# A change to a kernel

A Trainium2 kernel in raw Bass. Each change is traced through the code before it is run; then its result is given, and at the end why.

## The inputs

The reference program's inputs, by name, type and shape:

~~~text
L0_attn_x: float32 [32, 256, 128]
L0_attn_w_qkv: float32 [384, 128]
L0_attn_b_qkv: float32 [384]
L0_attn_w1_write: float32 [64, 128]
L0_attn_w2_write: float32 [64, 128]
L0_attn_w1_read: float32 [64, 128]
L0_attn_w2_read: float32 [64, 128]
L0_attn_w_out: float32 [128, 128]
L0_attn_b_out: float32 [128]
L0_attn_decay_logits: float32 [16]
L0_attn_bias_scale: float32 [16]
L0_ffn_Wg: float32 [128, 8]
L0_ffn_W1: float32 [8, 128, 256]
L0_ffn_W2: float32 [8, 128, 256]
L0_ffn_W3: float32 [8, 256, 128]
L0_c: float32 [32, 128]
L0_wmod: float32 [128, 768]
~~~

## The kernel

This version passes the check below. Parts that the changes do not touch are left out, as marked.

~~~python
import concourse.bass as bass
from concourse import mybir
from contextlib import ExitStack
fp32 = mybir.dt.float32
f32r = mybir.dt.float32r
bf16 = mybir.dt.bfloat16
i32 = mybir.dt.int32
u32 = mybir.dt.uint32
ALU = mybir.AluOpType
ACT = mybir.ActivationFunctionType
AX = mybir.AxisListType
P = 128
NB, T, D = 32, 256, 128
H, DH, PD = 16, 8, 4
NT = T // P
E, HF = 8, 256
NF = 4
NV = DH + 6 + 6
GR = 64
SCALE = float(DH) ** -0.5
EPS = 1e-5
MASK = -1e30
class Signal:
    def __init__(self, sem, per):
        self.sem, self.per = sem, per
def wait(eng, signal, batch, k=None):
    value = batch * signal.per + (signal.per if k is None else k)
    if not isinstance(value, int) or value > 0:
        eng.wait_ge(signal.sem, value)
def settle(eng, settled):
    eng.sem_inc(settled, 1)
JOBS = [
    (0, "k3", 0, 0), (0, "q3", 0, 1),
    (1, "norm", 2, 0), (1, "head1", -1, 1), (1, "line0", 2, 0),
    (2, "k0", 1, 1), (2, "q0", 1, 0), (2, "line1", 2, 1),
    (3, "max1", 0, 0), (3, "attnT", -1, 1), (3, "norm2", -2, 0),
    (4, "k1", 1, 1), (4, "q1", 1, 0), (4, "route", -2, 1),
    (5, "head0", 0, 0), (5, "out", -1, 1), (5, "qkv0", 2, 0),
    (6, "k2", 1, 1), (6, "q2", 1, 0), (6, "res", -1, 1),
    (7, "max0", 1, 0), (7, "qkv1", 2, 1),
]
SPLITS = (1, 2, 4, 5)
BANK = {name: bank for _, name, _, bank in JOBS}
def span(start, count):
    return slice(start, start + count) if isinstance(start, int) else bass.ds(start, count)
def one(batch):
    return span(batch, 1)
def live(batch):
    return not isinstance(batch, int) or 0 <= batch < NB
def before(n, b):
    bank, m = JOBS[n][3], n
    while True:
        m -= 1
        if m < 0:
            m, b = len(JOBS) - 1, b - 1
        if JOBS[m][3] == bank and live(b + JOBS[m][2]):
            return JOBS[m][1], b + JOBS[m][2]
        if isinstance(b, int) and b < -3:
            return None
def iterations(engine, body):
    for b in (-2, -1, 0, 1):
        body(b, b % 2)
    with engine.Fori(1, NB // 2 - 1) as i:
        body(i * 2, 0)
        body(i * 2 + 1, 1)
    for b in (NB - 2, NB - 1, NB, NB + 1):
        body(b, b % 2)
def pair_heads(p):
    g = p % 2
    return g, [(4 * (p // 2) + g + 2 * n, 2 * (p // 2) + n) for n in range(2)]
def build(nc, x, w_qkv, b_qkv, w1_write, w2_write, w1_read, w2_read, w_out, b_out,
          decay_logits, bias_scale, Wg, W1, W2, W3, c, wmod, out):
    with ExitStack() as whole:
        def sb(stack, name, shape, dt=fp32):
            return stack.enter_context(nc.sbuf_tensor(name, shape, dt))
        def sem(name):
            return whole.enter_context(nc.semaphore(name))
        def signal(name, per=1):
            return Signal(sem(name), per)
        x_all = sb(whole, "x_all", [P, NB * NT * D])
        h2_all = sb(whole, "h2_all", [P, NB * T])
        route_w = sb(whole, "route_w", [P, NB * NT * E])
        mod = sb(whole, "mod", [P, 6, NB])
        ident = sb(whole, "ident", [P, P])
        ones = sb(whole, "ones", [P, P])
        attention = whole.enter_context(ExitStack())
        a = lambda name, shape, dt=fp32: sb(attention, name, shape, dt)
        w_proj = a("w_proj", [P, 640])
        w_outT = a("w_outT", [P, P])
        bias_qkv = a("bias_qkv", [P, 3 * D])
        gate_bias = a("gate_bias", [P, NB])
        wg_sb = a("wg_sb", [P, E])
        identb = a("identb", [P, P], bf16)
        identr = a("identr", [P, P], f32r)
        causal = a("causal", [P, P], bf16)
        decay = a("decay", [P, H, P])
        decay_q = a("decay_q", [P, H])
        decay_k = a("decay_k", [P, H])
        bscale = a("bscale", [P, H])
        pick = a("pick", [P, 8, P], f32r)
        keep_f = a("keep_f", [P, 1])
        keep_i = a("keep_i", [P, 1])
        iota8 = a("iota8", [P, E])
        neg_half = a("neg_half", [P, 2 * NT * H])
        setup(nc, ExitStack(), sem, sb, locals())
        attend(nc, whole, attention, sb, sem, signal, locals())
        attention.close()
        experts(nc, whole, sb, sem, signal, locals())
def setup(nc, stack, sem, sb, v):
    x, mod, ident, ones = v["x"], v["mod"], v["ident"], v["ones"]
    w_proj, decay = v["w_proj"], v["decay"]
    with stack:
        s = lambda name, shape, dt=fp32: sb(stack, name, shape, dt)
        wq_raw = s("wq_raw", [P, 3, D])
        wl_raw = s("wl_raw", [PD * H, 4, D])
        wo_raw = s("wo_raw", [P, D])
        c_raw = s("c_raw", [NB, D])
        wmod_sb = s("wmod_sb", [P, 6 * D])
        bout = s("bout", [P, 1])
        logit = s("logit", [P, H])
        az = s("az", [P, H]); ez = s("ez", [P, H]); lz = s("lz", [P, H]); lam = s("lam", [P, H]); lam2 = s("lam2", [P, H])
        silu_c = s("silu_c", [P, NB])
        dist_i = s("dist_i", [P, P], i32); dist = s("dist", [P, P])
        col_i = s("col_i", [P, 1], i32); col = s("col", [P, 1]); rcol = s("rcol", [P, 1])
        e_i = s("e_i", [P, E], i32)
        mask0 = s("mask0", [P, P]); mask1 = s("mask1", [P, P])
        pick0 = s("pick0", [P, 8, P]); pick1 = s("pick1", [P, 8, P])
        kf = [s(f"kf{n}", [P, 1]) for n in range(7)]
        ga_abs = s("ga_abs", [P, 2, NB]); ga_sign = s("ga_sign", [P, 2, NB]); ga_two = s("ga_two", [P, 2, NB])
        tA = stack.enter_context(nc.psum_tensor("tA", [P, 512], fp32))
        tB = stack.enter_context(nc.psum_tensor("tB", [P, 512], fp32))
        tC = stack.enter_context(nc.psum_tensor("tC", [P, 512], fp32))
        ld_w, ld_c, ld_v, ld_x, ld_d = (sem(n) for n in ("ld_w", "ld_c", "ld_v", "ld_x", "ld_d"))
        pool_step, ident_ok, dist_ok, cols_ok = (sem(n) for n in ("pool_step", "ident_ok", "dist_ok", "cols_ok"))
        wT_ok, cT_ok, silu_ok, mod_ok, modded = (sem(n) for n in ("wT_ok", "cT_ok", "silu_ok", "mod_ok", "modded"))
        az_ok, ln_ok, lam_ok, arg_ok, exp_ok = (sem(n) for n in ("az_ok", "ln_ok", "lam_ok", "arg_ok", "exp_ok"))
        dve_step, act_step, setup_done = sem("dve_step"), sem("act_step"), sem("setup_done")
        xd = x.rearrange("b (t p) d -> p (b t) d", p=P)
        with nc.Block() as block:
            @block.sync
            def _(sp):
                sp.dma_start(wq_raw[:], v["w_qkv"].rearrange("(m p) d -> p m d", p=P)).then_inc(ld_w, 16)
                for n, w in enumerate(("w2_write", "w1_read", "w2_read", "w1_write")):
                    sp.dma_start(wl_raw[:, n, :], v[w]).then_inc(ld_w, 16)
                sp.dma_start(wo_raw[:], v["w_out"]).then_inc(ld_w, 16)
                for n in range(8):
                    k = NB * NT // 8
                    sp.dma_start(v["x_all"][:, n * k * D:(n + 1) * k * D].rearrange("p (n d) -> p n d", d=D), xd[:, n * k:(n + 1) * k, :]).then_inc(ld_x, 16)
                sp.wait_ge(ld_x, 128)
            @block.gpsimd
            def _(pool):
                n = [0]
                def step(ins):
                    ins.then_inc(pool_step, 1)
                    n[0] += 1
                    pool.wait_ge(pool_step, n[0])
                step(nc.gpsimd.memset(ident[:], 0.0))
                nc.gpsimd.affine_select(out=ident[:], in_=ident[:], compare_op=ALU.not_equal, fill=1.0, base=0,
                                        pattern=[[-1, P]], channel_multiplier=1).then_inc(ident_ok, 1)
                step(nc.gpsimd.iota(dist_i[:], pattern=[[1, P]], base=0, channel_multiplier=-1))
                nc.gpsimd.tensor_scalar(dist[:], dist_i[:], 0.0, None, ALU.max).then_inc(dist_ok, 1)
                step(nc.gpsimd.iota(col_i[:], pattern=[[0, 1]], base=0, channel_multiplier=1))
                step(nc.gpsimd.tensor_copy(col[:], col_i[:]))
                nc.gpsimd.tensor_scalar(rcol[:], col[:], -1.0, float(P), ALU.mult, ALU.add).then_inc(cols_ok, 1)
                step(nc.gpsimd.iota(e_i[:], pattern=[[1, E]], base=0, channel_multiplier=0))
                nc.gpsimd.tensor_copy(v["iota8"][:], e_i[:])
# ... lines 167 to 194 left out
            def _(pe):
                pe.wait_ge(ident_ok, 1)
                pe.wait_ge(ld_c, 16 * 2)
                nc.tensor.transpose(tC[:, 256:256 + NB], c_raw[:], ident[0:NB, 0:NB]).then_inc(cT_ok, 1)
                pe.wait_ge(ld_w, 16 * 6)
                for m in range(3):
# ... lines 201 to 206 left out
                for m in range(6):
                    last = nc.tensor.matmul(tC[:, m * NB:(m + 1) * NB], wmod_sb[:, m * D:(m + 1) * D], silu_c[:],
                                            start=True, stop=True)
                last.then_inc(mod_ok, 1)
            @block.scalar
            def _(act):
# ... lines 213 to 219 left out
                act.wait_ge(cT_ok, 1)
                nc.scalar.activation(silu_c[:], tC[:, 256:256 + NB], ACT.Silu).then_inc(silu_ok, 1)
                act.wait_ge(az_ok, 1)
                nc.scalar.activation(ez[:], az[:], ACT.Exp, scale=-1.0).then_inc(act_step, 1)
# ... lines 224 to 231 left out
            def _(dve):
                n = [0]
                def step(ins):
                    ins.then_inc(dve_step, 1)
                    n[0] += 1
                    dve.wait_ge(dve_step, n[0])
# ... lines 238 to 261 left out
                dve.wait_ge(mod_ok, 1)
                step(nc.vector.tensor_copy(mod[:], tC[:, 0:6 * NB].rearrange("p (m b) -> p m b", b=NB)))
                for m in (1, 4):
                    nc.vector.tensor_scalar(mod[:, m, :], mod[:, m, :], 1.0, None, ALU.add)
# ... lines 266 to 273 left out
def attend(nc, whole, stack, sb, sem, signal, v):
# ... lines 275 to 277 left out
    with stack.enter_context(ExitStack()):
        a = lambda name, shape, dt=fp32: sb(stack, name, shape, dt)
        KT = [a(f"KT{n}", [P, 8, T], f32r) for n in range(2)]
        QF = [a(f"QF{n}", [P, 8, T], f32r) for n in range(2)]
        QI = [a(f"QI{n}", [P, 8, T], f32r) for n in range(2)]
        VP = [a(f"VP{n}", [P, NT, H, 32]) for n in range(2)]
# ... lines 284 to 303 left out
        hT = a("hT", [P, T + 1])
        mtok = [a(f"mtok{n}", [P, NT, P], f32r) for n in range(2)]
        MT = [a(f"MT{n}", [P, 3 * P], f32r) for n in range(2)]
        tt = [a(f"tt{n}", [P, 2, NT, P]) for n in range(2)]
        PT = [a(f"PT{n}", [P, 2, 3 * P]) for n in range(2)]
# ... lines 309 to 317 left out
        ps = lambda name, shape: stack.enter_context(nc.psum_tensor(name, shape, fp32))
# ... lines 319 to 323 left out
        ready = {j: signal("ready_" + j) for _, j, _, _ in JOBS}
        used = {j: signal("used_" + j) for _, j, _, _ in JOBS}
        zeroed, dve_settled, pool_settled = sem("zeroed"), sem("dve_settled"), sem("pool_settled")
        init = sem("init")
        stats, var, rstd, normed = signal("stats", 2), signal("var"), signal("rstd"), signal("normed")
        stats2, var2, rstd2, normed2 = signal("stats2", 2), signal("var2"), signal("rstd2"), signal("normed2")
        eps1, eps2, centred, centred2 = (signal(n) for n in ("eps1", "eps2", "centred", "centred2"))
        prods, crossed, squares, sums = signal("prods"), signal("crossed"), signal("squares"), signal("sums")
        clamped, halved, guessed = signal("clamped"), signal("halved"), signal("guessed")
        newton_step, rscaled = signal("newton_step", 12), signal("rscaled")
        values, decayed = signal("values"), signal("decayed")
        packed = signal("packed", 2 * NF)
        v_done, h2_kept = signal("v_done"), signal("h2_kept")
        hi_done = signal("hi_done", 2 * NF)
        pre_ready, maxed = signal("pre_ready", 8), signal("maxed", 8)
        inc_ready, weighed = signal("inc_ready", 8), signal("weighed", 8)
        sc_ready, added, exped, pv_ready = (signal(n, 8) for n in ("sc_ready", "added", "exped", "pv_ready"))
        head_out = signal("head_out", 2)
        recip = signal("recip", 2)
        route_step, hot_done = signal("route_step", 4), signal("hot_done")
        gapped, gap_exp, probs, chosen, routed = (signal(n) for n in ("gapped", "gap_exp", "probs", "chosen", "routed"))
        def split_views(k, par, f):
            return (vals[k][par][:, f, :, :, :].rearrange("p t h c -> p (t h) c"),
                    packs[k][:, f, :, :, 0:3 * NV].rearrange("p t h (c v) -> p (t h) c v", c=3))
        with nc.Block() as block:
            @block.tensor
            def _(pe):
                def diagonal(bank_pair, n):
                    return bank_pair[:, n, :].rearrange("p (t k) -> p t k", t=2)[:, :, 0:P]
                def incidences(b, par, p):
                    g, heads = pair_heads(p)
                    rows = slice(GR * g, GR * g + GR)
                    if p % 2 == 0:
                        wait(pe, used[f"q{p // 2}"], b)
                    wait(pe, weighed, b, p)
                    for n, (h, j) in enumerate(heads):
                        for t in range(NT):
                            blk = slice(t * P, (t + 1) * P)
                            last = nc.tensor.matmul(inc[:, n, t, :], KT[par][rows, j, blk], QI[par][rows, j, blk],
                                                    start=True, stop=True)
                    last.then_inc(inc_ready.sem, 1)
                def scores(b, par, p):
                    g, heads = pair_heads(p)
                    rows = slice(GR * g, GR * g + GR)
                    wait(pe, exped, b, p)
                    if p % 4 == 0:
                        wait(pe, used["max0" if p < 4 else "max1"], b)
                    for n, (h, j) in enumerate(heads):
                        nc.tensor.matmul(sc[:, n, 0:T], KT[par][rows, j, 0:P], QF[par][rows, j, :],
                                         start=True, stop=False)
                        nc.tensor.matmul(sc[:, n, T:3 * P], KT[par][rows, j, P:T], QF[par][rows, j, P:T],
                                         start=False, stop=False)
                        nc.tensor.matmul(diagonal(sc, n), causal[:], identb[:].unsqueeze(1).broadcast_to([P, 2, P]),
                                         start=False, stop=False)
                        last = nc.tensor.matmul(sc[:, n, 0:3 * P], pick[rows, h % 8, :], MT[p // 4][rows, :],
                                                start=False, stop=True)
                    last.then_inc(sc_ready.sem, 1)
                def prescores(b, par, p):
                    g, heads = pair_heads(p)
                    rows = slice(GR * g, GR * g + GR)
                    if p % 2 == 0:
                        wait(pe, used[f"k{p // 2}"], b)
                        wait(pe, used[f"q{p // 2}"], b)
                    wait(pe, maxed, b, p)
                    for n, (h, j) in enumerate(heads):
                        nc.tensor.matmul(pre[:, n, 0:P], QF[par][rows, j, 0:P], KT[par][rows, j, 0:P],
                                         start=True, stop=False)
                        nc.tensor.matmul(pre[:, n, P:3 * P], QF[par][rows, j, P:T], KT[par][rows, j, :],
                                         start=False, stop=False)
                        last = nc.tensor.matmul(diagonal(pre, n), identb[:],
                                                causal[:].unsqueeze(1).broadcast_to([P, 2, P]), start=False, stop=True)
                    last.then_inc(pre_ready.sem, 1)
                def values_out(b, par, p):
                    g, heads = pair_heads(p)
                    if p == 0:
                        wait(pe, v_done, b)
                    if p % 4 == 0:
                        wait(pe, head_out, b, p // 4)
                    wait(pe, exped, b, p + 1)
                    for n, (h, j) in enumerate(heads):
                        rows = slice(32 * (h % 4), 32 * (h % 4) + 32)
                        quad = (p % 4) // 2
                        nc.tensor.matmul(pv[rows, quad, :], VP[par][:, 0, h, :], PT[p % 2][:, n, 0:T],
                                         start=True, stop=False)
                        last = nc.tensor.matmul(pv[rows, quad, P:T], VP[par][:, 1, h, :], PT[p % 2][:, n, T:T + P],
                                                start=False, stop=True)
                    last.then_inc(pv_ready.sem, 1)
                def job(n, b, par):
                    _, name, off, bk = JOBS[n]
                    jb = b + off
                    if (was := before(n, b)) is not None:
                        wait(pe, used[was[0]], was[1])
                    B = bank[bk]
                    if name == "norm":
                        wait(pe, normed, jb)
                        for t in range(NT):
                            last = nc.tensor.transpose(B[:, t * P:(t + 1) * P], xhat[:, t, :], ident[:])
                    elif name[:-1] == "qkv":
                        t = int(name[-1])
                        wait(pe, used["norm"], jb)
                        last = nc.tensor.matmul(B[:, 0:384], hT[:, 1 + t * P:1 + (t + 1) * P], w_proj[:, 0:384],
                                                start=True, stop=True)
                    elif name[:-1] == "line":
                        t = int(name[-1])
                        nc.tensor.matmul(B[:, 0:192], hT[:, 1 + t * P:1 + (t + 1) * P], w_proj[:, 384:576],
                                         start=True, stop=True)
                        last = nc.tensor.matmul(B[:, 192:256], hT[:, t * P:(t + 1) * P], w_proj[:, 576:640],
                                                start=True, stop=True)
                    elif name[:-1] in ("k", "q"):
                        f = int(name[-1])
                        wait(pe, packed, jb, 2 * f + (1 if name[0] == "k" else 2))
                        for j in range(2):
                            for t in range(NT):
                                src = packs[name[0]][:, f, t, 2 * j:2 * j + 2, :].rearrange("p h r -> p (h r)")
                                last = nc.tensor.matmul(B[:, (2 * j + t) * P:(2 * j + t + 1) * P], src, identr[:],
                                                        start=True, stop=True)
                    elif name[:-1] == "max":
                        half = int(name[-1])
                        wait(pe, maxed, jb, 4 * half + 4)
                        for n3, t in enumerate((0, 1, 1)):
                            last = nc.tensor.matmul(B[:, n3 * P:(n3 + 1) * P], mtok[half][:, t, :], identr[:],
                                                    start=True, stop=True)
                    elif name[:-1] == "head":
                        wait(pe, head_out, jb, int(name[-1]) + 1)
                        for t in range(NT):
                            for quad in range(2):
                                last = nc.tensor.transpose(B[:, (2 * t + quad) * P:(2 * t + quad + 1) * P],
                                                           headT[:, quad * T + t * P:quad * T + (t + 1) * P], ident[:])
                    elif name == "attnT":
                        wait(pe, used["head1"], jb)
                        for t in range(NT):
                            last = nc.tensor.transpose(B[:, t * P:(t + 1) * P], attn[:, t, :], ident[:])
                    elif name == "out":
                        wait(pe, used["attnT"], jb)
                        last = nc.tensor.matmul(B[:, 0:T], w_outT[:], attnT[:], start=True, stop=True)
                    elif name == "res":
                        wait(pe, used["out"], jb)
                        for t in range(NT):
                            last = nc.tensor.transpose(B[:, t * P:(t + 1) * P], yT[:, t * P:(t + 1) * P], ident[:])
                    elif name == "norm2":
                        wait(pe, normed2, jb)
                        for t in range(NT):
                            last = nc.tensor.transpose(B[:, t * P:(t + 1) * P], xhat2[:, t, :], ident[:])
                    elif name == "route":
                        wait(pe, used["norm2"], jb)
                        for t in range(NT):
                            last = nc.tensor.matmul(B[:, t * E:(t + 1) * E], h2T[:, t * P:(t + 1) * P], v["wg_sb"][:],
                                                    start=True, stop=True)
                    last.then_inc(ready[name].sem, 1)
                def body(b, par):
                    for p in range(8):
                        if p == 0 and live(b) and not live(b - 1):
                            incidences(b, par, 0)
                        if live(b):
                            scores(b, par, p)
                        small = [n for n, (slot, name, off, bk) in enumerate(JOBS) if slot == p and live(b + off)]
                        for n in small[:1]:
                            job(n, b, par)
                        if p < 3 and live(b):
                            prescores(b, par, p + 5)
                        if p >= 3 and live(b + 1):
                            prescores(b + 1, 1 - par, p - 3)
                        for n in small[1:2]:
                            job(n, b, par)
                        if p > 0 and live(b):
                            values_out(b, par, p - 1)
                        if p == 0 and live(b - 1):
                            values_out(b - 1, 1 - par, 7)
                        for n in small[2:]:
                            job(n, b, par)
                        if p < 7 and live(b):
                            incidences(b, par, p + 1)
                        if p == 7 and live(b) and live(b + 1):
                            incidences(b + 1, 1 - par, 0)
                pe.wait_ge(init, 1)
                iterations(pe, body)
            @block.vector
            def _(dve):
                def body(b, par):
                    for p in range(8):
                        if p == 0 and live(b) and not live(b - 1):
                            weigh(b, 0)
                        if live(b):
                            wait(dve, sc_ready, b, p + 1)
                            wait(dve, weighed, b, p + 1)
                            diag = sc[:, :, 0:512].rearrange("p n (t k) -> p n t k", t=2)[:, :, :, 0:P]
                            nc.vector.tensor_tensor(diag, diag, tt[p % 2][:], ALU.add).then_inc(added.sem, 1)
                        if p == 0 and live(b + 2):
                            first_stats(b + 2)
                        pb, pp = (b, p + 5) if p < 3 else (b + 1, p - 3)
                        if live(pb):
                            half, i = pp // 4, 4 * ((pp % 4) // 2) + pp % 2
                            g = pp % 2
                            wait(dve, pre_ready, pb, pp + 1)
                            if pp % 4 == 0:
                                wait(dve, ready[f"max{half}"], pb - 1)
                            at = GR * g + i
                            nc.vector.reduce_max(mtok[half][:, 0, at:at + 3:2], pre[:, :, 0:P], AX.X)
                            nc.vector.reduce_max(mtok[half][:, 1, at:at + 3:2], pre[:, :, P:3 * P], AX.X)\
                              .then_inc(maxed.sem, 1)
                        extras(b, par, p)
                        if p < 7 and live(b):
                            weigh(b, p + 1)
                        if p == 7 and live(b) and live(b + 1):
                            weigh(b + 1, 0)
                def weigh(b, p):
                    h0 = pair_heads(p)[1][0][0]
                    wait(dve, inc_ready, b, p + 1)
                    wait(dve, added, b, p - 1)
                    nc.vector.tensor_tensor(
                        tt[p % 2][:], inc[:], decay[:, h0:h0 + 3:2, :].unsqueeze(2).broadcast_to([P, 2, NT, P]),
                        ALU.mult).then_inc(weighed.sem, 1)
                def first_stats(jb):
                    wait(dve, normed, jb - 1)
                    settle(dve, dve_settled)
                    for t in range(NT):
                        nc.vector.bn_stats(st1[:, t, :], x_all[:, span(jb * T + t * D, D)]).then_inc(stats.sem, 1)
                    wait(dve, stats, jb, 2)
                    wait(dve, rstd, jb - 1)
                    settle(dve, dve_settled)
                    for t in range(NT):
                        last = nc.vector.bn_aggr(mv1[:, t, :], st1[:, t, :])
                    last.then_inc(var.sem, 1)
                def project(jb, par, t):
                    wait(dve, ready[f"qkv{t}"], jb)
                    if t == 0:
                        wait(dve, packed, jb - 2)
                        wait(dve, v_done, jb - 1)
                    B = bank[BANK[f"qkv{t}"]]
                    for n, k in enumerate("qk"):
                        nc.vector.tensor_tensor(
                            vals[k][par][:, :, t, :, 0:DH],
                            B[:, n * D:(n + 1) * D].rearrange("p (f h d) -> p f h d", f=NF, d=DH),
                            bias_qkv[:, n * D:(n + 1) * D].rearrange("p (f h d) -> p f h d", f=NF, d=DH), ALU.add)
                    nc.vector.tensor_tensor(v_stage[:, t, :], B[:, 2 * D:3 * D], bias_qkv[:, 2 * D:3 * D],
                                            ALU.add).then_inc(used[f"qkv{t}"].sem, 1)
                def extras(b, par, p):
                    if p == 1 and live(b - 1):
                        heads_norm(b - 1, 1)
                    if p == 4 and live(b - 2):
                        jb = b - 2
                        wait(dve, ready["route"], jb)
                        B = bank[BANK["route"]]
                        nc.vector.tensor_copy(lg[:], B[:, 0:NT * E].rearrange("p (t e) -> p t e", t=NT))\
                          .then_inc(used["route"].sem, 1)
                    if p == 4 and live(b - 2):
                        jb = b - 2
                        wait(dve, used["route"], jb)
                        settle(dve, dve_settled)
                        for t in range(NT):
                            last = nc.vector.max(top[:, t, :], lg[:, t, :])
                        last.then_inc(route_step.sem, 1)
                        wait(dve, route_step, jb, 1)
                        settle(dve, dve_settled)
                        for t in range(NT):
                            nc.vector.max_index(topi[:, t, :], top[:, t, :], lg[:, t, :])
                        wait(dve, gap_exp, jb - 1)
                        nc.vector.tensor_tensor(gap[:], top[:, :, 1], top[:, :, 0], ALU.subtract).then_inc(gapped.sem, 1)
                        wait(dve, gapped, jb)
                    if p == 5:
                        if live(b + 2):
                            wait(dve, squares, b + 2)
                            wait(dve, clamped, b + 1)
                            nc.vector.reduce_sum(norm_sq[:], square[:].rearrange("p k n c -> p (k n) c"), AX.X)\
                              .then_inc(sums.sem, 1)
                        if live(b):
                            heads_norm(b, 0)
                        if live(b + 2):
                            wait(dve, sums, b + 2)
                            wait(dve, newton_step, b + 1)
                            nc.vector.tensor_scalar(norm_cl[:], norm_sq[:], 1e-24, None, ALU.max)
                            nc.vector.tensor_scalar(norm_half[:], norm_sq[:], 1e-24, -0.5, ALU.max, ALU.mult)\
                              .then_inc(clamped.sem, 1)
                            wait(dve, clamped, b + 2)
                            nc.vector.tensor_scalar(bits[:], norm_cl[:].bitcast(i32), 1, None, ALU.logical_shift_right)\
                              .then_inc(halved.sem, 1)
                            project(b + 2, par, 0)
                            wait(dve, halved, b + 2)
                            nc.vector.tensor_scalar(guess[:], bits[:], -1.0, float(0x5F3759DF), ALU.mult, ALU.add)\
                              .then_inc(guessed.sem, 1)
                    if p == 6 and live(b - 1):
                        jb = b - 1
                        wait(dve, ready["res"], jb)
                        xs = x_all[:, span(jb * T, T)]
                        nc.vector.tensor_tensor(xs, bank[BANK["res"]][:, 0:T], xs, ALU.add).then_inc(used["res"].sem, 1)
                        wait(dve, used["res"], jb)
                        wait(dve, normed2, jb - 1)
                        settle(dve, dve_settled)
                        for t in range(NT):
                            nc.vector.bn_stats(st2[:, t, :], x_all[:, span(jb * T + t * D, D)]).then_inc(stats2.sem, 1)
                        wait(dve, stats2, jb, 2)
                        wait(dve, rstd2, jb - 1)
                        settle(dve, dve_settled)
                        for t in range(NT):
                            last = nc.vector.bn_aggr(mv2[:, t, :], st2[:, t, :])
                        last.then_inc(var2.sem, 1)
                    if p == 6 and live(b - 2):
                        nc.vector.tensor_copy(topf[:], topi[:]).then_inc(chosen.sem, 1)
                        wait(dve, gap_exp, b - 2)
                        nc.vector.tensor_scalar(eg1[:], egap[:], 1.0, None, ALU.add).then_inc(route_step.sem, 1)
                    if p == 7 and live(b + 2):
                        project(b + 2, par, 1)
                    if p == 7 and live(b - 2):
                        jb = b - 2
                        wait(dve, route_step, jb, 2)
                        nc.vector.reciprocal(p12[:, :, 0], eg1[:]).then_inc(route_step.sem, 1)
                        wait(dve, route_step, jb, 3)
                        nc.vector.tensor_tensor(p12[:, :, 1], p12[:, :, 0], egap[:], ALU.mult).then_inc(probs.sem, 1)
                        wait(dve, chosen, jb)
                        wait(dve, probs, jb)
                        nc.vector.tensor_tensor(
                            hot[:], v["iota8"][:].unsqueeze(1).unsqueeze(1).broadcast_to([P, 2, NT, E]),
                            topf[:, :, 0:2].rearrange("p t n -> p n t").unsqueeze(3).broadcast_to([P, 2, NT, E]),
                            ALU.is_equal).then_inc(route_step.sem, 1)
                        wait(dve, route_step, jb, 4)
                        nc.vector.tensor_tensor(
                            hot[:], hot[:], p12[:].rearrange("p t n -> p n t").unsqueeze(3).broadcast_to([P, 2, NT, E]),
                            ALU.mult).then_inc(hot_done.sem, 1)
                        wait(dve, hot_done, jb)
                        nc.vector.tensor_tensor(route_w[:, span(jb * (NT * E), NT * E)],
                                                hot[:, 0].rearrange("p t e -> p (t e)"),
                                                hot[:, 1].rearrange("p t e -> p (t e)"), ALU.add).then_inc(routed.sem, 1)
                def heads_norm(jb, half):
                    wait(dve, ready[f"head{half}"], jb)
                    wait(dve, used[f"head{1 - half}"], jb if half else jb - 1)
                    B = bank[BANK[f"head{half}"]][:, :].rearrange("p (t q r) -> p t q r", t=NT, r=32)
                    nc.vector.reciprocal(rden[:], B[:, :, :, DH]).then_inc(recip.sem, 1)
                    wait(dve, recip, jb, half + 1)
                    if half == 0:
                        wait(dve, ready["attnT"], jb - 1)
                    nc.vector.tensor_tensor(
                        attn[:, :, 64 * half:64 * half + 64].rearrange("p t (q d) -> p t q d", d=DH), B[:, :, :, 0:DH],
                        rden[:].unsqueeze(3).broadcast_to([P, NT, 8, DH]), ALU.mult).then_inc(used[f"head{half}"].sem, 1)
                nc.vector.memset(three_halves[:], 1.5)
                for n in range(2):
                    nc.vector.memset(mtok[n][:].bitcast(fp32), 0.0)
                    nc.vector.memset(VP[n][:], 0.0)
                    nc.vector.memset(vals["k"][n][:, :, 1, :, DH:DH + 6], 0.0)
                    nc.vector.memset(vals["q"][n][:, :, 0, :, DH:DH + 6], 0.0)
                for k in "kq":
                    nc.vector.memset(packs[k][:, :, :, :, 3 * NV:GR].bitcast(fp32), 0.0)
                nc.vector.memset(hT[:, 0:1], 0.0).then_inc(zeroed, 1)
                dve.wait_ge(zeroed, 1)
                for n in range(2):
                    last = nc.vector.memset(VP[n][:, :, :, DH:DH + 1], 1.0)
                last.then_inc(init, 1)
                dve.wait_ge(init, 1)
                iterations(dve, body)
            @block.scalar
            def _(act):
                def evacuate(name, b, par):
                    B = bank[BANK[name]]
                    wait(act, ready[name], b)
                    done = used[name].sem
                    if name == "norm":
                        nc.scalar.activation(hT[:, 1:T + 1], B[:, 0:T], ACT.Identity, bias=mod[:, 0, one(b)],
                                             scale=mod[:, 1, one(b)]).then_inc(done, 1)
                    elif name[:-1] == "line":
                        t = int(name[-1])
                        if t == 0:
                            wait(act, prods, b - 1)
                        nc.scalar.activation(lines[:, t, :], B[:, 0:256], ACT.Copy).then_inc(done, 1)
                    elif name[:-1] == "k":
                        f = int(name[-1])
                        nc.scalar.activation(KT[par][:, 2 * f:2 * f + 2, :],
                                             B[:, :].rearrange("p (j t) -> p j t", j=2), ACT.Copy).then_inc(done, 1)
                    elif name[:-1] == "q":
                        f = int(name[-1])
                        src = B[:, :].rearrange("p (j t) -> p j t", j=2)
                        nc.scalar.activation(QF[par][:, 2 * f:2 * f + 2, :], src, ACT.Copy, scale=v["keep_f"][:])
                        nc.scalar.activation(QI[par][:, 2 * f:2 * f + 2, :], src, ACT.Copy,
                                             scale=v["keep_i"][:]).then_inc(done, 1)
                    elif name[:-1] == "max":
                        half = int(name[-1])
                        wait(act, sc_ready, b - 1, 4 * half + 4)
                        nc.scalar.activation(MT[half][:], B[:, 0:3 * P], ACT.Copy, scale=-1.0).then_inc(done, 1)
                    elif name == "attnT":
                        nc.scalar.activation(attnT[:], B[:, 0:T], ACT.Copy).then_inc(done, 1)
                    elif name == "out":
                        wait(act, ready["res"], b - 1)
                        nc.scalar.activation(yT[:], B[:, 0:T], ACT.Identity, bias=v["gate_bias"][:, one(b)],
                                             scale=mod[:, 2, one(b)]).then_inc(done, 1)
                    elif name == "norm2":
                        wait(act, ready["route"], b - 1)
                        wait(act, h2_kept, b - 1)
                        nc.scalar.activation(h2T[:], B[:, 0:T], ACT.Identity, bias=mod[:, 3, one(b)],
                                             scale=mod[:, 4, one(b)]).then_inc(done, 1)
                def split_high(jb, par, f):
                    if f == 0:
                        wait(act, decayed, jb)
                        wait(act, used["qkv1"], jb)
                    for n, k in enumerate("kq"):
                        wait(act, ready[f"{k}{f}"], jb - 1)
                        src, dst = split_views(k, par, f)
                        high = slice(0, 2) if k == "k" else slice(0, 3, 2)
                        nc.scalar.activation(dst[:, :, high, :], src.unsqueeze(2).broadcast_to([P, NT * 4, 2, NV]),
                                             ACT.Copy).then_inc(hi_done.sem, 1)
                def heads_out(jb, half):
                    wait(act, pv_ready, jb, 4 * half + 4)
                    wait(act, ready[f"head{1 - half}"], jb if half else jb - 1)
                    nc.scalar.activation(headT[:], pv[:, :, :].rearrange("p q t -> p (q t)"),
                                         ACT.Copy).then_inc(head_out.sem, 1)
                def body(b, par):
                    for p in range(8):
                        small = [(name, off) for slot, name, off, bk in JOBS if slot == p and live(b + off)]
                        for n in range(3):
                            if n == 2 and p == 0 and live(b - 1):
                                heads_out(b - 1, 1)
                            if n == 2 and p == 4 and live(b):
                                heads_out(b, 0)
                            if n < len(small):
                                name, off = small[n]
                                if name[:-1] not in ("qkv", "head") and name not in ("res", "route"):
                                    evacuate(name, b + off, (par + off) % 2)
                            if n == 0 and live(b):
                                wait(act, added, b, p + 1)
                                wait(act, pv_ready, b, p - 1)
                                nc.scalar.activation(PT[p % 2][:], sc[:, :, 0:3 * P], ACT.Exp).then_inc(exped.sem, 1)
                        if p in SPLITS and live(b + 1):
                            split_high(b + 1, 1 - par, SPLITS.index(p))
                        if p == 1 and live(b + 1):
                            wait(act, used["qkv1"], b + 1)
                            wait(act, pv_ready, b - 1)
                            nc.scalar.activation(VP[1 - par][:, :, :, 0:DH].rearrange("p t h d -> p (t h) d"),
                                                 v_stage[:].rearrange("p t (h d) -> p (t h) d", d=DH),
                                                 ACT.Copy).then_inc(v_done.sem, 1)
                        if p == 4 and live(b + 2):
                            wait(act, crossed, b + 2)
                            wait(act, sums, b + 1)
                            nc.scalar.activation(square[:], cross[:], ACT.Square).then_inc(squares.sem, 1)
                        if p == 5 and live(b - 2):
                            wait(act, gapped, b - 2)
                            wait(act, probs, b - 3)
                            nc.scalar.activation(egap[:], gap[:], ACT.Exp).then_inc(gap_exp.sem, 1)
# ... lines 758 to 760 left out
            def _(pool):
                def body(b, par):
                    for p in range(8):
                        if p == 0 and live(b + 2):
                            inverse_std(b + 2, var, mv1, ve1, eps1, rs1, rstd)
                            normalise(b + 2, rstd, mv1, rs1, xhat, centred, normed, ready["norm"])
                        if p == 0 and live(b - 2):
                            inverse_std(b - 2, var2, mv2, ve2, eps2, rs2, rstd2)
                            normalise(b - 2, rstd2, mv2, rs2, xhat2, centred2, normed2, ready["norm2"])
                        if p == 4 and live(b + 2):
                            cross_products(b + 2)
                        if p in SPLITS and live(b + 1):
                            split_rest(b + 1, 1 - par, SPLITS.index(p))
                        if p == 4 and live(b - 2):
                            wait(pool, used["norm2"], b - 2)
                            nc.gpsimd.tensor_copy(h2_all[:, span((b - 2) * T, T)], h2T[:]).then_inc(h2_kept.sem, 1)
                        if p == 2 and live(b + 2):
                            products(b + 2)
                        if p == 6 and live(b + 2):
                            inverse_norms(b + 2)
                        if p == 6 and live(b + 2):
                            line_values(b + 2, par)
                def inverse_std(jb, var, mv, ve, eps_done, rs, done):
                    wait(pool, var, jb)
                    settle(pool, pool_settled)
                    nc.gpsimd.tensor_scalar(ve[:], mv[:, :, 1], EPS, None, ALU.add).then_inc(eps_done.sem, 1)
                    wait(pool, eps_done, jb)
                    wait(pool, normed if done is rstd else normed2, jb - 1)
                    nc.gpsimd.tensor_tensor(rs[:], ve[:], v["neg_half"][:, 0:NT], ALU.pow).then_inc(done.sem, 1)
                def normalise(jb, rstd, mv, rs, xhat, centred, done, read):
                    each = [P, NT, D]
                    wait(pool, read, jb - 1)
                    nc.gpsimd.tensor_tensor(xhat[:], x_all[:, span(jb * T, T)].rearrange("p (t d) -> p t d", t=NT),
                                            mv[:, :, 0:1].broadcast_to(each), ALU.subtract).then_inc(centred.sem, 1)
                    wait(pool, rstd, jb)
                    wait(pool, centred, jb)
                    nc.gpsimd.tensor_tensor(xhat[:], xhat[:], rs[:].unsqueeze(2).broadcast_to(each), ALU.mult)\
                      .then_inc(done.sem, 1)
                def products(jb):
                    wait(pool, used["line1"], jb)
                    wait(pool, crossed, jb - 1)
                    col = {k: lines[:, :, 64 * k:64 * k + 64].rearrange("p t (h i) -> p t h i", i=PD) for k in range(4)}
# ... lines 803 to 812 left out
                def cross_products(jb):
                    wait(pool, prods, jb)
                    wait(pool, squares, jb - 1)
                    wait(pool, values, jb - 1)
                    nc.gpsimd.tensor_tensor(cross[:, 0], prod[0][:, 0], prod[1][:, 0], ALU.subtract)
                    parts = [t[:, 1, :, :].rearrange("p n (a c) -> p n a c", a=2) for t in (*prod, cross)]
                    nc.gpsimd.tensor_tensor(parts[2][:, :, :, 0:3:2], parts[1][:, :, :, 0:3:2], parts[0][:, :, :, 0:3:2],
                                            ALU.subtract)
                    nc.gpsimd.tensor_tensor(parts[2][:, :, :, 1], parts[0][:, :, :, 1], parts[1][:, :, :, 1],
                                            ALU.subtract).then_inc(crossed.sem, 1)
# ... lines 823 to 852 left out
                def split_rest(jb, par, f):
                    for n, k in enumerate("kq"):
                        src, dst = split_views(k, par, f)
                        wait(pool, hi_done, jb, 2 * f + n + 1)
                        nc.gpsimd.tensor_tensor(dst[:, :, 2 if k == "k" else 1, :], src, dst[:, :, 0, :].bitcast(fp32),
                                                ALU.subtract).then_inc(packed.sem, 1)
                pool.wait_ge(init, 1)
                iterations(pool, body)
def experts(nc, whole, sb, sem, signal, v):
    C, NC, TC = 512, NB * T // 512, 4
    x_all, h2_all, route_w, mod, ident = v["x_all"], v["h2_all"], v["route_w"], v["mod"], v["ident"]
    with whole.enter_context(ExitStack()) as stack:
# ... lines 865 to 878 left out
        ps = lambda name, shape: stack.enter_context(nc.psum_tensor(name, shape, fp32))
# ... lines 880 to 888 left out
        scaled, summed, stored = signal("scaled"), signal("summed"), signal("stored", 16)
        def chunks(engine, body):
            for n in (0, 1):
                body(n, n)
            with engine.Fori(1, NC // 2 - 1) as i:
                body(i * 2, 0)
                body(i * 2 + 1, 1)
            for n in (NC - 2, NC - 1):
                body(n, n % 2)
        def last_chunk(ch):
            return isinstance(ch, int) and ch == NC - 1
        def first_chunk(ch):
            return isinstance(ch, int) and ch == 0
        outd = v["out"].rearrange("b (t p) d -> p (b t) d", p=P)
        with nc.Block() as block:
            @block.sync
            def _(sp):
                for n, w in enumerate(("W1", "W2")):
                    sp.dma_start(raw[n][:].rearrange("p (e h) -> p e h", e=E), v[w].rearrange("e d h -> d e h"))\
                      .then_inc(w_loaded, 16)
                sp.dma_start(w3[:], v["W3"].rearrange("e (m p) d -> p (e m) d", p=P)).then_inc(w3_loaded, 16)
                def body(ch, par):
                    wait(sp, summed, ch)
                    wait(sp, stored, ch - 1)
                    sp.dma_start(outd[:, span(ch * TC, TC), :], result[par][:].rearrange("p (t d) -> p t d", t=TC))\
                      .then_inc(stored.sem, 16)
                chunks(sp, body)
                wait(sp, stored, NC - 1)
            @block.tensor
            def _(pe):
                def down(ch, e):
                    wait(pe, hidden, ch, 2 * e + 2)
                    wait(pe, y_added, ch, e - 1)
                    for t in range(TC):
                        for m in range(2):
                            last = nc.tensor.matmul(y[e % 2][:, t, :], hid[e % 2][m][:, t * P:(t + 1) * P],
                                                    w3[:, 2 * e + m, :], start=(m == 0), stop=(m == 1))
                    last.then_inc(y_ready.sem, 1)
                def body(ch, par):
                    wait(pe, x_low, ch)
                    for e in range(E):
                        for m in range(2):
                            n = 2 * e + m
                            wait(pe, hidden, ch, n - 1)
                            cols = slice(n * P, (n + 1) * P)
                            for k in range(2):
                                for q, (w, xx) in enumerate(((w_hi, x_hi), (w_hi, x_lo), (w_lo, x_hi))):
                                    last = nc.tensor.matmul(up[m][k][:], w[k][:, cols], xx[par][:],
                                                            start=(q == 0), stop=(q == 2))
                            last.then_inc(up_ready.sem, 1)
                            if m == 0:
                                if e > 0:
                                    down(ch, e - 1)
                                elif not first_chunk(ch):
                                    down(ch - 1, E - 1)
                        if e == 2:
                            wait(pe, diag_ready, ch)
                            wait(pe, gate_done, ch - 1)
                            nc.tensor.matmul(gate_ps[:, 0:2 * D], v["ones"][:],
                                             diag[par][:].rearrange("p b d -> p (b d)"), start=True, stop=True)\
                              .then_inc(gate_ready.sem, 1)
# ... lines 950 to 955 left out
                def split(ch, par):
                    wait(act, up_ready, ch - 2)
                    nc.scalar.activation(x_hi[par][:], h2_all[:, span(ch * C, C)], ACT.Copy).then_inc(x_high.sem, 1)
                def body(ch, par):
                    for e in range(E):
                        for m in range(2):
                            n = 2 * e + m
                            wait(act, up_ready, ch, n + 1)
                            wait(act, hidden, ch, n - 1)
                            nc.scalar.activation(act_u[m][:], up[m][0][:], ACT.Silu).then_inc(silued.sem, 1)
                        if e == 2:
                            wait(act, gate_ready, ch)
                            wait(act, scaled, ch - 2)
                            nc.scalar.activation(gate[par][:].rearrange("p b d -> p (b d)"), gate_ps[:, 0:2 * D],
                                                 ACT.Copy).then_inc(gate_done.sem, 1)
                        if e == 3 and not last_chunk(ch):
                            split(ch + 1, 1 - par)
# ... lines 973 to 979 left out
                def split(ch, par):
                    wait(dve, x_high, ch)
                    nc.vector.tensor_tensor(x_lo[par][:], h2_all[:, span(ch * C, C)], x_hi[par][:].bitcast(fp32),
                                            ALU.subtract).then_inc(x_low.sem, 1)
# ... lines 984 to 998 left out
                def body(ch, par):
                    for e in range(E):
                        for m in range(2):
                            n = 2 * e + m
                            wait(dve, silued, ch, n + 1)
                            wait(dve, y_ready, ch, e - 1)
                            nc.vector.tensor_tensor(hid[e % 2][m][:], act_u[m][:], up[m][1][:], ALU.mult)\
                              .then_inc(hidden.sem, 1)
                        if e > 0:
                            accumulate(ch, par, e - 1)
                        elif not first_chunk(ch):
                            accumulate(ch - 1, 1 - par, E - 1)
                        if e == 3 and not last_chunk(ch):
                            split(ch + 1, 1 - par)
# ... lines 1013 to 1021 left out
                def finish(ch, par):
                    wait(pool, y_added, ch)
                    wait(pool, gate_done, ch)
                    wait(pool, summed, ch - 1)
                    nc.gpsimd.tensor_tensor(
                        gated[:].rearrange("p (b t d) -> p b t d", b=2, t=NT),
                        acc[par][:].rearrange("p (b t) d -> p b t d", b=2),
                        gate[par][:].unsqueeze(2).broadcast_to([P, 2, NT, D]), ALU.mult).then_inc(scaled.sem, 1)
                    wait(pool, scaled, ch)
                    wait(pool, stored, ch - 2)
                    nc.gpsimd.tensor_tensor(result[par][:], gated[:], x_all[:, span(ch * C, C)], ALU.add)\
                      .then_inc(summed.sem, 1)
                def body(ch, par):
                    wait(pool, gate_ready, ch - 2)
                    for n in range(2):
                        last = nc.gpsimd.tensor_tensor(diag[par][:, n, :], ident[:], mod[:, 5, one(ch * 2 + n)].broadcast_to([P, D]), ALU.mult)
                    last.then_inc(diag_ready.sem, 1)
                    if not first_chunk(ch):
                        finish(ch - 1, 1 - par)
                chunks(pool, body)
                finish(NC - 1, (NC - 1) % 2)
_INS = ["x", "w_qkv", "b_qkv", "w1_write", "w2_write", "w1_read", "w2_read", "w_out", "b_out", "decay_logits", "bias_scale"]
_INS = ["L0_attn_" + n for n in _INS] + ["L0_ffn_Wg", "L0_ffn_W1", "L0_ffn_W2", "L0_ffn_W3", "L0_c", "L0_wmod"]
def kernel(**inputs):
    import numpy as _np
    import concourse.bacc as _bacc
    from concourse import mybir as _mybir
    from concourse.bass_utils import run_bass_kernel_spmd as _run
    nc = _bacc.Bacc("TRN2", target_bir_lowering=False, num_devices=1)
    arrays, args = {}, []
    for name in _INS:
        arr = _np.ascontiguousarray(inputs[name])
        arrays[f"in_{name}"] = arr
        args.append(nc.dram_tensor(f"in_{name}", arr.shape, _mybir.dt.from_np(arr.dtype), kind="ExternalInput").ap())
    out = nc.dram_tensor("out", (NB, T, D), _mybir.dt.float32, kind="ExternalOutput").ap()
# ... lines 1057 to 1059 left out
~~~

## The check

Each version is built for the chip and then run in the instruction-level simulator with its race detector on. The run must end, and the outputs must be finite and agree with the reference within bounds. A version can fail by a data race, a semaphore race, a deadlock, NaN or inf, wrong values, a read of memory that it has not written, or a refusal by the build. The simulator fills memory that was never written with NaN and refuses most reads of bytes that still belong to an earlier tile.

## Change 1, to the kernel above

~~~diff
--- before.py
+++ after.py
@@ -31,7 +31,7 @@
     eng.sem_inc(settled, 1)
 JOBS = [
     (0, "k3", 0, 0), (0, "q3", 0, 1),
-    (1, "norm", 2, 0), (1, "head1", -1, 1), (1, "line0", 2, 0),
+    (1, "head1", -1, 0), (1, "norm", 2, 1), (1, "line0", 2, 0),
     (2, "k0", 1, 1), (2, "q0", 1, 0), (2, "line1", 2, 1),
     (3, "max1", 0, 0), (3, "attnT", -1, 1), (3, "norm2", -2, 0),
     (4, "k1", 1, 1), (4, "q1", 1, 0), (4, "route", -2, 1),
@@ -58,12 +58,12 @@
         if isinstance(b, int) and b < -3:
             return None
 def iterations(engine, body):
-    for b in (-2, -1, 0, 1):
+    for b in range(-2, 4):
         body(b, b % 2)
-    with engine.Fori(1, NB // 2 - 1) as i:
+    with engine.Fori(2, NB // 2 - 1) as i:
         body(i * 2, 0)
         body(i * 2 + 1, 1)
-    for b in (NB - 2, NB - 1, NB, NB + 1):
+    for b in range(NB - 2, NB + 3):
         body(b, b % 2)
 def pair_heads(p):
     g = p % 2
@@ -425,6 +425,7 @@
                                                 start=True, stop=True)
                     elif name[:-1] == "line":
                         t = int(name[-1])
+                        wait(pe, used["norm"], jb)
                         nc.tensor.matmul(B[:, 0:192], hT[:, 1 + t * P:1 + (t + 1) * P], w_proj[:, 384:576],
                                          start=True, stop=True)
                         last = nc.tensor.matmul(B[:, 192:256], hT[:, t * P:(t + 1) * P], w_proj[:, 576:640],
@@ -623,8 +624,8 @@
                         nc.vector.tensor_scalar(eg1[:], egap[:], 1.0, None, ALU.add).then_inc(route_step.sem, 1)
                     if p == 7 and live(b + 2):
                         project(b + 2, par, 1)
-                    if p == 7 and live(b - 2):
-                        jb = b - 2
+                    if p == 3 and live(b - 3):
+                        jb = b - 3
                         wait(dve, route_step, jb, 2)
                         nc.vector.reciprocal(p12[:, :, 0], eg1[:]).then_inc(route_step.sem, 1)
                         wait(dve, route_step, jb, 3)
~~~

### Trace

1. The diff, hunk by hunk.
- `JOBS`: slot 1 becomes head1 (bank 0), norm (bank 1), line0 (bank 0). Before, it was norm (0), head1 (1), line0 (0). This alters `BANK`, `before()`, PE order and ACT order.
- `iterations`: prefix b = -2..3, loop i = 2..14 (b = 4..29), tail b = 30..34.
- PE `line`: adds `wait(pe, used["norm"], jb)`.
- DVE `extras`: the routing tail (`p12`, `hot`, `route_w`; `route_step`, `probs`, `hot_done`, `routed`) moves from p 7 with jb = b-2 to p 3 with jb = b-3.

2. Bank chains, middle trip, from `before()`, which returns the last live job on the same bank.
- head1 (bank 0) follows k3: PE waits `used["k3"]`, raised by the ACT copy that reads bank 0.
- norm (bank 1) follows q3: PE waits `used["q3"]`, raised by the second q activation.
- line0 (bank 0) follows head1: PE waits `used["head1"]`, raised by the final DVE multiply in `heads_norm`. The earlier reader of that bank, the reciprocal, is covered by `wait(dve, recip, jb, half + 1)`.
- k0 (bank 1) follows norm: PE waits `used["norm"]`. q0 follows line0, and line1 follows k0.
Every reader takes its bank through `bank[BANK[...]]`, and PE writes `bank[bk]` from the same tuple, so no reader keeps the old bank. The Trainium skill's PSUM page makes two engines on one bank and quadrant a collision even at different bytes; each handover above has a completion semaphore.

3. Does line0 read `hT` before ACT has written it? Formerly its bank predecessor was norm, so the bank wait served for data too. That wait is now on head1. The added `wait(pe, used["norm"], jb)` with jb = b+2 has value b+3, and `used["norm"]` is raised once per batch by the `hT` activation. The data dependency is restored. line1 gets the same wait, already met.

4. Can ACT overwrite `hT` while PE still reads the previous batch? ACT waits `ready["norm"]` for jb. PE issued qkv1 of jb-1 in slot 7 of the previous trip, before this norm. The skill's TensorE page states that matmuls complete in program order, so `ready["norm"]` implies those reads ended. The bank swap leaves that order alone.

5. Slot 1 as a possible cycle, all jobs live. PE issues scores(b,1), head1(b-1), prescores(b,6), norm(b+2), values_out(b,0), line0(b+2), incidences(b,2).
- head1 waits `head_out` for b-1, count 2. ACT raises it in p 0 at n == 2, needing `pv_ready` count 8 from values_out(b-1,7), which PE issued in p 0.
- ACT in p 1 skips head1 at n = 0, then runs the exp, which needs `added` (b,2). DVE adds after scores(b,1) and weigh(b,1), whose incidences were issued at p 0.
- DVE then takes `pre_ready` (b,7), from prescores issued after head1, and runs heads_norm(b-1,1), raising `used["head1"]`.
- ACT at n = 1 evacuates norm, whose input `normed` comes from Pool after DVE `first_stats` in p 0. At n = 2 it evacuates line0.
- line0's waits need only heads_norm and the norm evacuation. Neither needs incidences(b,2), which comes later on PE; weigh(b,2) is after heads_norm on DVE.
The order has no circle.

6. Edge trips of slot 1. At b = -2, -1 and 0 head1 is not live, so PE's `small` is [norm, line0] and line0 runs from `small[1:2]`. ACT has the same filtered list: norm at n = 0, line0 at n = 1. At b = 0 the norm evacuation precedes the exp and needs only `ready["norm"]`, which PE issues before line0. For line0 at b = 0, `before` gives k3 of batch 0; at b = -1 it walks back to qkv0 of batch 0; at b = -2 it ends with None. At b = 30, 31 and 32, norm and line0 name batches above 31, so head1 stands alone.

7. Do the loop bounds keep the symbolic body live? `live` returns True for any expression, so the -3 offset needs b >= 3 and the +2 offset needs b <= 29. The body spans b = 4..29, giving b-3 from 1 to 26 and b+2 up to 31. The moved tail handles jb 0 at b = 3 (prefix), 1..26 in the loop and 27..31 at b = 30..34. That is 32 batches, each once. At b = 34 every other guard is false. Parity is kept: 4 is even, and the tail uses `b % 2`.

8. `route_step` has four increments per batch. For jb = 0: the maximum raises 1 at b = 2, p 4; eg1 raises 2 at b = 2, p 6; the reciprocal raises 3 and the first `hot` raises 4 at b = 3, p 3. Only then does b = 3, p 4 raise 5, the first step of jb = 1. Waits for 1, 2, 3 and 4 therefore meet the increments intended, and all increments come from DVE. At loop entry (b = 4, jb = 1) the first wait is 6, raised by eg1 at b = 3, p 6.

9. Do the tail's inputs survive the longer gap?
- `egap`: ACT rewrites it at p 5 after `wait(act, probs, b - 3)`. For trip b that is the batch DVE finishes at p 3 of the same trip. The `probs` increment sits on the last `egap` reader, so the overwrite is held; DVE does not need ACT's p 5 to reach p 3.
- `eg1` and `topf`: rewritten at p 6, after the p 3 tail, which waited for `route_step` 3 (the `eg1` read) and `hot_done` (later than the `topf` read, with `route_step` 4 also waited).
- `topi`: rewritten at p 4. Its reader, the `topf` copy, raises `chosen`, for which p 3 waits.
- `p12` and `hot`: private to the tail. The next `p12` write comes a trip later, after `hot_done`. The last `hot` read carries `routed`, with no printed wait; does the next trip's `hot` write race it? Between them lie DVE waits on later DVE increments, such as `route_step` count 1 at p 4, and VectorE is a strict FIFO on the skill's pages. That closes it.

10. Were p 7's waits covering a later DVE instruction? What follows at p 7 and p 0 are weigh (waits `inc_ready`, `added`), the diag add (`sc_ready`, `weighed`), and `first_stats` (`normed`, `stats`, `rstd`). Each names its own dependency. In `route_w`, each batch has its own 16 columns, and the experts block begins after this block ends. The left-out lines (`products`, `line_values`) touch none of the moved names as far as printed code shows.

11. Weighing. No open fault remains. The riskiest access is line0's read of `hT`, whose old protection went with the bank swap; the added `wait(pe, used["norm"], jb)` closes it. Next is ACT's `egap` overwrite, held by `wait(act, probs, b - 3)`. The forecast is that the version should pass.

Verdict before the run: it passes the check (chance of passing: 91 in 100).

### Result

The version passed the check.

## Why change 1 passed

A near version failed with a data race:

~~~text
RaceCondition: Single-core race (core 0)
WRITE(hT) without proper synchronization with prior op READ(hT) which is PE instruction #18, but this WRITE is only synchronized with PE instructions through #17.
Prior Instruction I-264 :  PE Matmult out=[dt.float32@bank0_set:[[512, 128], [1, 192]]] in=[dt.float32@w_proj_set+384:[[640, 128], [1, 192]], dt.float32@hT_set+1:[[257, 128], [1, 128]]] start_tensor_calc=True stop_tensor_calc=True tile_size=(128, 128) tile_position=(0, 0) 
[cut]
~~~

From that version to this one:

~~~diff
--- before.py
+++ after.py
@@ -426,4 +426,5 @@
                     elif name[:-1] == "line":
                         t = int(name[-1])
+                        wait(pe, used["norm"], jb)
                         nc.tensor.matmul(B[:, 0:192], hT[:, 1 + t * P:1 + (t + 1) * P], w_proj[:, 384:576],
                                          start=True, stop=True)
~~~

The weakest place is line0's read of `hT`. In the kernel before the change norm and line0 shared bank 0, so `before()` handed line0 `used["norm"]`: one wait covered both the bank and the data. With norm on bank 1, `before()` looks only at bank 0. It gives line0 head1, or k3 of batch 0 at b = 0, qkv0 of batch 0 at b = -1, and nothing at b = -2. None of these means that ACT has written that batch's `hT`. The added `wait(pe, used["norm"], jb)` does, because the `hT` activation raises it.

The near version lacks only that line. Its message names a PE read of `hT_set+1` with `w_proj_set+384`, 192 columns wide, out to bank 0: that is the first `line` matmul with t = 0. The `hT` write was ordered only through PE #17, while the read is #18. The writer is likely the norm activation, which waits for `ready["norm"]` from transposes issued just before line0; the likely trip is b = -2.

The deciding rule comes from the code (which semaphore is raised where) and the message. The TensorE page's program order for matmuls covers the previous batch's `hT` readers, which are issued before norm.

The trace in hindsight. The forecast was right. Step 3 decided it: it saw that the bank wait had also served for data and that the new line restores this. Recounted: value b+3, loop b = 4..29, tail batches 1 + 26 + 5 = 32, `route_step` wait 6 at b = 4, and the `before()` results for b = 0, -1 and -2. Step 10's list of what follows at p 7 and p 0 leaves out the `reduce_max` pair at p 0, which has its own wait for `pre_ready`. The near run confirms the pair in step 3, seen there as a write after a read. The pass settles, for the checker, step 9's doubt over the unwaited `routed` and step 5's search for a cycle. Step 10 rests partly on the left-out `products` and `line_values`. Chip behaviour is not run.

To carry over. When a change moves a producer to another PSUM bank, check whether the consumer's bank-reuse wait was also its only data wait on the SBUF buffer that the producer's evacuation fills, and test the first trips, where the bank has no predecessor.
